# A change to a kernel

A Trainium2 kernel in raw Bass. Each change is traced through the code before it is run; then its result is given, and at the end why.

## The inputs

From the reference program:

~~~python
kernel_name = 'mk_gnn_ffn_d1_gnn_r8_c888c3'
~~~

The reference program's inputs, by name, type and shape:

~~~text
x: float32 [6250, 256]
src: int32 [100000]
dst: int32 [100000]
L0_gnn_W_dis: float32 [16, 256]
L0_ffn_Wr: float32 [256, 8]
L0_ffn_br: float32 [8]
L0_ffn_W1: float32 [8, 256, 256]
L0_ffn_b1: float32 [8, 256]
L0_ffn_g1: float32 [8, 256]
L0_ffn_be1: float32 [8, 256]
L0_ffn_m1: float32 [8, 256]
L0_ffn_v1: float32 [8, 256]
L0_ffn_W2: float32 [8, 256, 256]
L0_ffn_b2: float32 [8, 256]
L0_ffn_g2: float32 [8, 256]
L0_ffn_be2: float32 [8, 256]
L0_ffn_m2: float32 [8, 256]
L0_ffn_v2: float32 [8, 256]
L0_ffn_Wo: float32 [8, 256, 256]
L0_ffn_bo: float32 [8, 256]
~~~

## The kernel

This version passes the check below. Parts that the changes do not touch are left out, as marked.

~~~python
from contextlib import ExitStack
import concourse.bass as bass
from concourse import mybir
from concourse.alu_op_type import AluOpType as ALU
ACT = mybir.ActivationFunctionType
AX = mybir.AxisListType
F32 = mybir.dt.float32
F32R = mybir.dt.float32r
BF16 = mybir.dt.bfloat16
I32 = mybir.dt.int32
DVE_ENGINE = mybir.EngineType.DVE
PE_ENGINE = mybir.EngineType.PE
P = 128
def graph_mixture(nc, x, src, dst, w_dis, wr, br, bn1, bn2, w1, w2, wo, bo, out):
    N, D = x.shape
    E = src.shape[0]
    Q = w_dis.shape[0]
    NE = wr.shape[1]
    KC = D // P
    NB = -(-N // P)
# ... lines 21 to 26 left out
    SB = 8
    UN = 2
    STEPS = -(-(NT + NB - 1) // (SB * UN)) * SB * UN
    NBATCH = STEPS // SB
    SH = STEPS // 2
    ROW = D + Q
    MW = D + 2
# ... lines 34 to 38 left out
    LC = 8
    CH = (NB - 1) // LC
# ... lines 41 to 46 left out
    with top:
        def sem(name):
            return top.enter_context(nc.semaphore(name))
        def sb(ctx, name, shape, dt):
            return ctx.enter_context(nc.sbuf_tensor(name, shape, dt, side="right" if ctx is graph else "left"))
        bank = [top.enter_context(nc.psum_tensor(f"bank{i}", [P, 512], F32)) for i in range(8)]
# ... lines 53 to 62 left out
        dst_step = sb(graph, "dst_step", [P, NBATCH, SB], F32)
        q_parts = sb(graph, "q_parts", [P, NB * 3 * Q], BF16)
        at = sb(graph, "at", [P, NBATCH, SB], I32)
        acc_at, q_at = at[0:1], at[32:33]
        many = sb(graph, "many", [P, 1], I32)
        iota = sb(graph, "iota", [P, P], F32)
        lane = sb(graph, "lane", [P, 1], F32)
        with ExitStack() as pa:
            x_tile = sb(pa, "x_tile", [P, 2, LC, D], F32)
# ... lines 72 to 96 left out
            wd_in = sb(pa, "wd_in", [Q, D], F32)
            wd_t = sb(pa, "wd_t", [P, KC, Q], F32)
# ... lines 99 to 101 left out
            stats = sb(pa, "stats", [P, LC, 6], F32)
            mv = sb(pa, "mv", [P, LC, 2], F32)
            var = sb(pa, "var", [P, LC], F32)
            sd = sb(pa, "sd", [P, LC], F32)
            rstd = sb(pa, "rstd", [P, LC], F32)
            qr = sb(pa, "qr", [P, LC * Q], F32)
            qr2 = sb(pa, "qr2", [P, LC * Q], F32)
# ... lines 109 to 111 left out
            tail_cleared = sem("tail_cleared")
            raw_in = [sem("raw_in0"), sem("raw_in1")]
            hi_done, lo_done = sem("hi_done"), sem("lo_done")
            cleared, consts = sem("cleared"), sem("consts")
            dve_a, act_a, pool_a = sem("dve_a"), sem("act_a"), sem("pool_a")
            n_ready, pref_done = sem("n_ready"), sem("pref_done")
            dprime, sel_ready, sel_used = sem("dprime"), sem("sel_ready"), sem("sel_used")
            evac, rowt_done, rowt_copied, rows_out = sem("evac"), sem("rowt_done"), sem("rowt_copied"), sem("rows_out")
            part_done, bn_var, bn_sd = sem("part_done"), sem("bn_var"), sem("bn_sd")
            var_ready, sd_ready, xn_ready = sem("var_ready"), sem("sd_ready"), sem("xn_ready")
            xt_done, xt_copied, q_done, q_copied = sem("xt_done"), sem("xt_copied"), sem("q_done"), sem("q_copied")
            table_out, xnq_free = [sem("table_out0"), sem("table_out1")], sem("xnq_free")
            def chunks(eng, body, before_last=None):
                with eng.Fori(0, CH // 2) as it:
                    body(it * 2, LC, 0)
                    body(it * 2 + 1, LC, 1)
                if before_last:
                    before_last()
                body(CH, 1, 0)
            block = pa.enter_context(nc.Block())
            @block.sync
            def _(sp):
                sp.wait_ge(cleared, 2)
                for a, t in ((dst, dst_i), (src, src_i)):
                    sp.dma_start(t[:, 0:TC - 1, :], a[0:FULL * P].rearrange("(c p e) -> p c e", p=P, e=P)).then_inc(edges_in, 16)
                    sp.dma_start(t[0:LAST, TC - 1, :], a[FULL * P:(NT - 1) * P].rearrange("(p e) -> p e", e=P)).then_inc(edges_in, 16)
                    sp.dma_start(t[LAST:LAST + 1, TC - 1, 0:ETAIL], a[(NT - 1) * P:E].rearrange("(p e) -> p e", p=1)).then_inc(edges_in, 16)
                sp.dma_start(wd_in[:], w_dis).then_inc(small_in, 16)
                sp.dma_start(wr_sb[:], wr.rearrange("(k p) e -> p k e", p=P)).then_inc(small_in, 16)
                sp.dma_start(br_sb[:], br.partition_broadcast(P)).then_inc(small_in, 16)
                sp.dma_start(bo_sb[:], bo).then_inc(small_in, 16)
                def load_x(c, par):
                    sp.dma_start(x_tile[:, par], x[bass.ds(c * (LC * P), LC * P), :].rearrange("(b p) d -> p b d", p=P)).then_inc(x_in[par], 16)
                load_x(0, 0)
                load_x(1, 1)
                sp.wait_ge(n_ready, 1)
                for n, a in enumerate((*bn1, *bn2)):
                    sp.dma_start(par_in[n], a.rearrange("e (m p) -> (e m) p", p=P)).then_inc(small_in, 16)
                for layer, w in enumerate((w1, w2, wo)):
                    for e in range(NE):
                        n = layer * NE + e
                        if n >= 2:
                            sp.wait_ge(lo_done, n - 1)
                        sp.dma_start(raw[:, n % 2, :].rearrange("p (k h) -> p k h", k=KC),
                                     w[e].rearrange("(k p) h -> p k h", p=P)).then_inc(raw_in[n % 2], 16)
                with sp.Fori(1, CH // 2) as it:
                    for par_ in range(2):
                        sp.wait_ge(xn_ready, it * 2 + par_ - 1)
                        load_x(it * 2 + par_, par_)
                sp.wait_ge(xn_ready, CH - 1)
                sp.wait_ge(tail_cleared, 1)
                sp.dma_start(x_tile[0:TAIL, 0, 0, :], x[(NB - 1) * P:N, :]).then_inc(x_in[0], 16)
                sp.wait_ge(rowt_copied, TC)
                flat = rows_ap.rearrange("k (s e) -> (k s) e", e=P)
                whole = STEPS // P
                sp.dma_start(flat[0:whole * P, :].rearrange("(c p) e -> p c e", p=P), rows_sb[:, 0:whole, :]).then_inc(rows_out, 16)
                sp.dma_start(flat[whole * P:STEPS, :], rows_sb[0:STEPS - whole * P, whole, :]).then_inc(rows_out, 16)
                sp.wait_ge(rows_out, 32)
            @block.gpsimd
            def _(pool):
# ... lines 172 to 177 left out
                nc.gpsimd.affine_select(out=ident[:], in_=ones[:], compare_op=ALU.is_equal, fill=0.0, base=0,
                                        pattern=[[-1, P]], channel_multiplier=1).then_inc(consts, 1)
                nc.gpsimd.affine_select(out=tri[:], in_=ones[:], compare_op=ALU.is_gt, fill=0.0, base=0,
                                        pattern=[[1, P]], channel_multiplier=-1).then_inc(consts, 1)
                nc.gpsimd.iota(iota_s[:], pattern=[[1, STEPS]], base=0, channel_multiplier=0,
                               allow_small_or_imprecise_dtypes=True).then_inc(consts, 1)
                nc.gpsimd.iota(iota[:], pattern=[[1, P]], base=0, channel_multiplier=0,
                               allow_small_or_imprecise_dtypes=True).then_inc(consts, 1)
                nc.gpsimd.iota(lane[:], pattern=[[0, 1]], base=0, channel_multiplier=1,
                               allow_small_or_imprecise_dtypes=True).then_inc(consts, 1)
                for n in range(3 * NE):
                    pool.wait_ge(hi_done, n + 1)
                    nc.gpsimd.tensor_tensor(out=wl[:, n, :], in0=raw[:, n % 2, :], in1=wh[:, n, :].bitcast(F32),
                                            op=ALU.subtract).then_inc(lo_done, 1)
                def body(c, nb, par_):
                    pool.wait_ge(q_copied, c + 1)
                    pool.dma_start(table_ap[bass.ds(c * (LC * P), nb * P), :].rearrange("(b p) r -> p b r", p=P),
                                   xnq[:, par_, 0:nb, :]).then_inc(table_out[par_], 16)
                    pool.wait_ge(table_out[par_], (c - par_) * 8 + 16)
                    pool.sem_inc(xnq_free, 1)
                chunks(pool, body, lambda: [
                    pool.wait_ge(xn_ready, CH - 1),
                    nc.gpsimd.memset(x_tile[:, 0, 0, :], 0.0).then_inc(tail_cleared, 1)])
            @block.scalar
            def _(act):
                for n in range(3 * NE):
                    act.wait_ge(raw_in[n % 2], 16 * (n // 2 + 1))
# ... lines 205 to 218 stand in the diff
                pe.wait_ge(consts, 2)
                pe.wait_ge(n_ready, 1)
                nc.tensor.matmul(bank[6][:, 0:TC], tri[:], npair[:], start=True, stop=True)
                nc.tensor.matmul(bank[6][:, TC:2 * TC], ones[:], npair[:], start=True, stop=True).then_inc(pref_done, 1)
                pe.wait_ge(dprime, 1)
                for c in range(TC):
                    pe.wait_ge(sel_ready, c + 1)
                    for n, lhs in enumerate((src_f[:, c, :], dst_f[:, c, :], t_fs[:, c:c + 1].broadcast_to([P, P]))):
                        for h in range(2):
                            mm = nc.tensor.matmul(bank[2 * n + h][:, 0:SH], lhs, sel[:, h * SH:(h + 1) * SH],
                                                  start=(c == 0), stop=(c == TC - 1))
                    mm.then_inc(sel_used, 1)
                pe.wait_ge(small_in, 16 * 14)
                for n in range(10):
                    nc.tensor.transpose(bank[7][:, n * 2 * NE:(n + 1) * 2 * NE], par_in[n], ident[0:2 * NE, 0:2 * NE])
                for k in range(KC):
                    mm = nc.tensor.transpose(bank[7][:, 160 + k * Q:160 + (k + 1) * Q], wd_in[:, k * P:(k + 1) * P], ident[0:Q, 0:Q])
                mm.then_inc(part_done, 1)
                pe.wait_ge(evac, 1)
                for c in range(TC):
# ... lines 239 to 242 left out
                    nc.tensor.transpose(bank[6 + c % 2][:, 0:P], dclamp[:, c * P:(c + 1) * P], ident[:]).then_inc(rowt_done, 1)
                def body(c, nb, par_):
                    pe.wait_ge(xn_ready, c + 1)
                    for j in range(nb + 1):
                        if j < nb:
                            if j >= 2:
                                pe.wait_ge(xt_copied, c * LC + j - 1)
                            for k in range(KC):
                                mm = nc.tensor.transpose(bank[j % 2][:, k * P:(k + 1) * P], xnq[:, par_, j, k * P:(k + 1) * P], ident[:])
                            mm.then_inc(xt_done, 1)
                        if j >= 1:
                            pe.wait_ge(xt_copied, c * LC + j)
                            for k in range(KC):
                                mm = nc.tensor.matmul(bank[2][:, (j - 1) * Q:j * Q], xt[:, (j - 1) % 2, k * P:(k + 1) * P], wd_t[:, k, :],
                                                      start=(k == 0), stop=(k == KC - 1))
                            mm.then_inc(q_done, 1)
                chunks(pe, body)
            @block.vector
            def _(dve):
                done = [0]
                def link(ins):
                    done[0] += 1
                    ins.then_inc(dve_a, 1)
                    dve.wait_ge(dve_a, done[0])
# ... lines 267 to 289 left out
                for c in range(TC):
                    last = V.tensor_scalar(dst_f[:, c, :], dst_f[:, c, :], t_fm[:, c:c + 1], None, ALU.add)
                last.then_inc(dprime, 1)
                dve.wait_ge(consts, 5)
                for c in range(TC):
# ... lines 295 to 299 left out
                    V.scalar_tensor_tensor(out=sel[:], in0=iota_s[:], scalar=t_st[:, c:c + 1], in1=below[:],
                                           op0=ALU.is_ge, op1=ALU.mult).then_inc(sel_ready, 1)
                dve.wait_ge(sel_used, TC)
                srcv, dstv = (t[:].rearrange("p k s -> p (k s)") for t in (src_step, dst_step))
                atall = at[:].rearrange("p k s -> p (k s)")
                for h in range(2):
                    cols = slice(h * SH, (h + 1) * SH)
                    V.tensor_copy(srcv[:, cols], bank[0 + h][:, 0:SH])
                    V.scalar_tensor_tensor(out=dstv[:, cols], in0=iota_s[:, cols], scalar=-float(P), in1=bank[2 + h][:, 0:SH],
                                           op0=ALU.mult, op1=ALU.add)
                    link(V.tensor_tensor(below[:, cols], iota_s[:, cols], bank[4 + h][:, 0:SH], ALU.add))
                V.tensor_scalar(atall[0:1, :], below[0:1, :], float(NB - 1), float(MW), ALU.min, ALU.mult)
                V.tensor_scalar(atall[32:33, :], below[32:33, :], float(NB - 1), float(3 * Q), ALU.min, ALU.mult)
# ... lines 313 to 315 left out
                V.tensor_copy(par[:].rearrange("p a b -> p (a b)"), bank[7][:, 0:160])
                link(V.tensor_copy(wd_t[:].rearrange("p k q -> p (k q)"), bank[7][:, 160:160 + KC * Q]))
                pv = par[:].rearrange("p (l n) m -> p l n m", l=2)
                V.tensor_scalar(bn_v[:], pv[:, :, 4, :], BN_EPS, None, ALU.add).then_inc(bn_var, 1)
                for c in range(TC):
                    dve.wait_ge(rowt_done, c + 1)
                    V.tensor_copy(rows_sb[:, c, :], bank[6 + c % 2][:, 0:P]).then_inc(rowt_copied, 1)
                per = 8
                base = done[0]
                here = [0, 0]
                def link_c(ins):
# ... lines 327 to 334 stand in the diff
                    link_c(last)
                    V.memset(scan[:, 0:1], 0.0)
                    for j in range(nb):
                        last = V.bn_aggr(mv[:, j, :], stats[:, j, :])
                    link_c(last)
                    V.tensor_scalar(var[:, 0:nb], mv[:, 0:nb, 1], LN_EPS, None, ALU.add).then_inc(var_ready, 1)
                    dve.wait_ge(sd_ready, c + 1)
                    link_c(V.reciprocal(rstd[:, 0:nb], sd[:, 0:nb]))
                    dve.wait_ge(xnq_free, c + 1)
# ... lines 344 to 349 stand in the diff
                    q1 = qr[:, 0:nb * Q].rearrange("p (b q) -> p b q", q=Q)
                    q2 = qr2[:, 0:nb * Q].rearrange("p (b q) -> p b q", q=Q)
                    link_c(V.tensor_copy(qp[:, :, 0, :], qv))
                    link_c(V.tensor_tensor(q1, qv, qp[:, :, 0, :], ALU.subtract))
# ... lines 354 to 362 stand in the diff
                    link2[0] += 1
                    ins.then_inc(dve_a, 1)
                    dve.wait_ge(dve_a, base + link2[0])
                link_e(V.reciprocal(bn_v[:], bn_d[:]))
                link_e(V.tensor_tensor(bn_s[:], pv[:, :, 1, :], bn_v[:], ALU.mult))
                link_e(V.tensor_tensor(bn_c[:], pv[:, :, 0, :], pv[:, :, 3, :], ALU.subtract))
                link_e(V.tensor_tensor(bn_c[:], bn_c[:], bn_s[:], ALU.mult))
                V.tensor_tensor(bn_c[:], bn_c[:], pv[:, :, 2, :], ALU.add)
        acc = sb(top, "acc", [P, NB * MW], F32)
        with ExitStack() as pb:
            rows = sb(pb, "rows", [P, UN * SB * ROW], F32)
            index = sb(pb, "index", [P, UN, SB], I32)
            hot_t = sb(pb, "hot_t", [P, UN, SB * P], BF16)
            hot = sb(pb, "hot", [P, UN, SB, P], F32)
            e_sc = sb(pb, "e_sc", [P, UN, SB], F32)
            msg = sb(pb, "msg", [P, UN, SB, MW], F32)
            rowsv = rows[:].rearrange("p (u s r) -> p u s r", u=UN, s=SB)
            index_ready, gathered = sem("index_ready"), [sem(f"gathered{u}") for u in range(UN)]
            index_used, bc_in = sem("index_used"), [sem(f"bc_in{u}") for u in range(UN)]
            hot_t_ready, qd_done, weights_ready = sem("hot_t_ready"), sem("qd_done"), sem("weights_ready")
# ... lines 383 to 388 stand in the diff
                with sp.Fori(0, ITERS) as it:
                    for u in range(UN):
                        k = it * UN + u
                        sp.wait_ge(qd_done, k + 1)
                        sp.dma_start(hot_t[:, u, :], rows_ap[bass.ds(k, 1), :].rearrange("a e -> (a e)").partition_broadcast(P)
                                     ).then_inc(bc_in[u], 16)
            @block.gpsimd
            def _(pool):
                with pool.Fori(0, ITERS) as it:
                    for u in range(UN):
                        k = it * UN + u
                        pool.wait_ge(scaled, k + 1)
                        nc.gpsimd.tensor_copy(index[:, u, :], src_step[:, bass.ds(k, 1), :].rearrange("p k s -> p (k s)")).then_inc(index_ready, 1)
                        pool.wait_ge(index_ready, k + 1)
                        pool.sem_inc(gather_turn, 1)
                        for s in range(SB):
                            pool.indirect_dma_start(out=rowsv[:, u, s, :], out_offset=None, in_=table_ap,
                                                    in_offset=bass.IndirectOffsetOnAxis(ap=index[:, u, s:s + 1], axis=0)).then_inc(gathered[u], 16)
            @block.tensor
            def _(pe):
                def q_of_destinations(k, u):
                    pe.wait_ge(hot_t_ready, k + 1)
                    pe.wait_ge(weights_ready, k + 1)
                    _, at = nc.values_load_multi_w_load_instructions(
# ... lines 413 to 432 stand in the diff
                with act.Fori(0, ITERS) as it:
                    for u in range(UN):
                        k = it * UN + u
                        act.wait_ge(weights_ready, k + 1 + UN)
                        act.wait_ge(gathered[u], (it + 1) * (16 * SB))
                        for s in range(SB):
                            last = nc.scalar.activation(msg[:, u, s, 0:D], rowsv[:, u, s, 0:D], ACT.Copy,
                                                        scale=msg[:, u, s, D:D + 1]).then_inc(msg_ready, 1)
                        act.wait_ge(msg_ready, k * SB + SB)
                        act.sem_inc(scaled, 1)
            @block.vector
            def _(dve):
                V = nc.vector
                dve.sem_inc(weights_ready, UN)
# ... lines 447 to 484 stand in the diff
            src_c = sb(pg, "src_c", [P, 1], I32)
            dst_c = sb(pg, "dst_c", [P, 1], I32)
            dst_l = sb(pg, "dst_l", [P, 1], F32)
            rows_s = sb(pg, "rows_s", [P, ROW], F32)
            rows_d = sb(pg, "rows_d", [P, ROW], F32)
            msg_g = sb(pg, "msg_g", [P, MW], F32)
            prod_g = sb(pg, "prod_g", [P, Q], F32)
# ... lines 492 to 495 left out
            NGB = NB // BG
            LG = 3 + 2 * NGB
            def tiles(eng, body, before=None):
                value = eng.value_load(many[0:1, 0:1], min_val=0, max_val=1)
                with eng.If(value > 0):
                    if before:
                        before()
                    with eng.Fori(0, NT - 1) as t:
                        body(t, P)
                    body(NT - 1, ETAIL)
            block = pg.enter_context(nc.Block())
            @block.gpsimd
            def _(pool):
                def body(t, ne):
                    pool.wait_ge(g_used, t + 1)
                    pool.sem_inc(g_turn, 1)
                    for a, c in ((src, src_c), (dst, dst_c)):
                        pool.dma_start(c[0:ne, :], a[bass.ds(t * P, ne)].rearrange("(p e) -> p e", e=1)).then_inc(g_idx, 16)
                    pool.wait_ge(g_idx, 32 * t + 32)
                    pool.sem_inc(g_turn, 1)
                    for c, rows_ in ((src_c, rows_s), (dst_c, rows_d)):
                        pool.indirect_dma_start(out=rows_[0:ne, :], out_offset=None, in_=table_ap,
                                                in_offset=bass.IndirectOffsetOnAxis(ap=c[0:ne, :], axis=0)).then_inc(g_rows, 16)
                tiles(pool, body)
            @block.tensor
            def _(pe):
                def body(t, ne):
                    for c in range(NGB):
                        pe.wait_ge(g_hot, t * NGB + c + 1)
                        for j in range(BG):
                            mm = nc.tensor.matmul(bank[j][:, 0:MW], hot_g[0:ne, j, :], msg_g[0:ne, :], start=True, stop=True)
                        mm.then_inc(g_mm, 1)
                tiles(pe, body)
            @block.vector
            def _(dve):
                V = nc.vector
                dve.sem_inc(g_used, 1)
                def body(t, ne):
                    n = [0]
                    def link(ins):
                        n[0] += 1
                        ins.then_inc(g_dve, 1)
                        dve.wait_ge(g_dve, t * LG + n[0] + 1)
                    dve.wait_ge(g_rows, 32 * t + 32)
                    V.tensor_copy(dst_l[0:ne, :], dst_c[0:ne, :])
                    link(V.tensor_tensor(prod_g[0:ne, :], rows_s[0:ne, D:ROW], rows_d[0:ne, D:ROW], ALU.mult))
                    link(V.tensor_reduce(e_g[0:ne, :], prod_g[0:ne, :], AX.X, ALU.add))
                    V.tensor_scalar(msg_g[0:ne, D:D + 1], e_g[0:ne, :], 0.0, None, ALU.max)
                    link(V.tensor_scalar(msg_g[0:ne, D + 1:MW], e_g[0:ne, :], -1.0, 0.0, ALU.mult, ALU.max))
                    link(V.tensor_scalar(msg_g[0:ne, 0:D], rows_s[0:ne, 0:D], msg_g[0:ne, D:D + 1], None, ALU.mult))
                    for c in range(NGB):
                        for j in range(BG):
                            last = V.tensor_scalar(hot_g[0:ne, j, :], iota[0:ne, :], float(j * P), dst_l[0:ne, :], ALU.add, ALU.is_equal)
                        last.then_inc(g_hot, 1)
                        dve.wait_ge(g_mm, t * NGB + c + 1)
                        if c < NGB - 1:
                            link(V.tensor_scalar(dst_l[0:ne, :], dst_l[0:ne, :], -float(BG * P), None, ALU.add))
                        for j in range(BG):
                            a = acc[:, (c * BG + j) * MW:(c * BG + j + 1) * MW]
                            last = V.tensor_tensor(a, a, bank[j][:, 0:MW], ALU.add)
                        link(last)
                    V.memset(e_g[:], 0.0).then_inc(g_used, 1)
                    assert n[0] == LG, (n[0], LG)
                def clear():
                    V.memset(acc[:], 0.0).then_inc(g_dve, 1)
# ... lines 561 to 563 left out
        with ExitStack() as pc:
# ... lines 565 to 605 left out
            block = pc.enter_context(nc.Block())
            @block.sync
            def _(sp):
                def load(g, nb, par):
                    rows_g = bass.ds(g * TOK, nb * P)
                    sp.dma_start(xng[:, 0:nb, :], table_ap[rows_g, 0:D].rearrange("(b p) d -> p b d", p=P)).then_inc(c_in, 16)
                    if nb == GB:
                        sp.dma_start(xg[:], x[rows_g, :].rearrange("(b p) d -> p b d", p=P)).then_inc(c_in, 16)
                    else:
                        sp.dma_start(xg[0:TAIL, 0, :], x[(NB - 1) * P:N, :]).then_inc(c_in, 16)
                def body(g, nb, par, nxt):
                    if nxt:
                        sp.wait_ge(c_xt, g + 1)
                        load(g + 1, nxt, 1 - par)
                    sp.wait_ge(c_gout, 16 * (g + 1))
                    sp.sem_inc(turn, 1)
                    for e in range(NE):
                        sp.wait_ge(split_2, g * 16 + 2 * e + 2)
                        sp.sem_inc(turn, 1)
                        sp.dma_start(gate_bc[:, e % NW, 0:nb * P], gates_ap[e:e + 1, bass.ds(g * TOK, nb * P)].rearrange("a n -> (a n)").partition_broadcast(P)
                                     ).then_inc(c_bc[e % NW], 16)
                groups(sp, load, body)
            @block.gpsimd
            def _(pool):
                def gates_out(g, nb, par):
                    pool.wait_ge(c_gtf, g + 1)
                    pool.dma_start(gates_ap[:, bass.ds(g * TOK, nb * P)], gate_t[:, par, 0:nb * P]).then_inc(c_gout, 16)
                def body(g, nb, par, nxt):
                    if nxt:
                        gates_out(g + 1, nxt, 1 - par)
                    pool.wait_ge(c_fin, g + 3)
                    if nb == GB:
                        pool.dma_start(out[bass.ds(g * TOK, TOK), :].rearrange("(b p) d -> p b d", p=P),
                                       accv[:, bass.ds(g * GB, GB), 0:D]).then_inc(c_out, 16)
                    else:
                        pool.dma_start(out[(NB - 1) * P:N, :], accv[0:TAIL, NB - 1, 0:D]).then_inc(c_out, 16)
# ... lines 642 to 645 left out
            def _(pe):
                M = nc.tensor.matmul
                pe.sem_inc(mm_3, 2)
                pe.sem_inc(c_yt, 1)
                def turn(g, nb, par):
                    pe.wait_ge(c_xhat, g + 1)
                    pe.wait_ge(c_fin, g + 1)
                    for k in range(KC):
                        for j in range(nb):
                            mm = nc.tensor.transpose(bank[6 + k][:, j * P:(j + 1) * P], xg[:, j, k * P:(k + 1) * P], ident[:])
                    mm.then_inc(c_xt, 1)
                def logits(g, nb, par):
                    pe.wait_ge(c_xtf, 2 * (g + 1))
                    for j in range(nb):
                        for k in range(KC):
                            mm = M(bank[6][:, j * NE:(j + 1) * NE], xt_f[:, k, j * P:(j + 1) * P], wr_sb[:, k, :],
                                   start=(k == 0), stop=(k == KC - 1))
                    mm.then_inc(c_lg, 1)
                def turn_gates(g, nb, par):
                    pe.wait_ge(c_gate, g + 1)
                    for j in range(nb):
                        mm = nc.tensor.transpose(bank[7][0:NE, j * P:(j + 1) * P], gate[:, j, :], ident[:])
                    mm.then_inc(c_gt, 1)
# ... lines 669 to 673 left out
                def body(g, nb, par, nxt):
                    T = nb * P
                    def layer_1(e):
                        pe.wait_ge(c_split, g + 1)
                        for m in range(2):
                            pe.wait_ge(relu_1, g * 16 + e * 2 + m + 1)
                            for k in range(KC):
                                mm = three(bank[m][:, 0:T], e, k, m, xh[:, par, k, 0:T], xl[:, par, k, 0:T], k == 0, k == KC - 1)
                            mm.then_inc(mm_1, 1)
                    def layer_2(e):
                        pe.wait_ge(split_1, g * 16 + e * 2 + 2 + 2)
                        for m in range(2):
                            pe.wait_ge(relu_2, g * 16 + e * 2 + m + 1)
                            for k in range(KC):
                                mm = three(bank[2 + m][:, 0:T], NE + e, k, m, h_hi[:, 0, e % 2, k, 0:T], h_lo[:, 0, e % 2, k, 0:T], k == 0, k == KC - 1)
                            mm.then_inc(mm_2, 1)
                    def layer_3(e):
# ... lines 691 to 696 left out
                        for m in range(KC):
                            for k in range(KC):
                                mm = three(bank[4 + m][:, 0:T], 2 * NE + e, k, m, h_hi[:, 1, e % 2, k, 0:T], h_lo[:, 1, e % 2, k, 0:T],
                                           False, e == NE - 1 and k == KC - 1)
                        mm.then_inc(mm_3, 1)
# ... lines 702 to 717 left out
                    for j in range(nb):
                        for m in range(KC):
                            mm = nc.tensor.transpose(bank[6 + j // 2][:, (j % 2 * KC + m) * P:(j % 2 * KC + m + 1) * P],
                                                     y_t[:, m, j * P:(j + 1) * P], ident[:])
                    mm.then_inc(c_yt, 1)
# ... lines 723 to 728 left out
            def _(act):
# ... lines 730 to 733 left out
                def norm(g, nb, par):
                    act.wait_ge(c_var, g + 1)
                    A(sd3[:, 0:nb], var3[:, 0:nb], ACT.Sqrt).then_inc(c_sd, 1)
                def turned(g, nb, par):
                    act.wait_ge(c_xt, g + 1)
                    for k in range(KC):
                        nc.scalar.copy(xt_f[:, k, 0:nb * P], bank[6 + k][:, 0:nb * P]).then_inc(c_xtf, 1)
# ... lines 741 to 743 left out
                def gates(g, nb, par):
# ... lines 745 to 747 left out
                    nc.scalar.copy(gate_t[:, par, 0:nb * P], bank[7][0:NE, 0:nb * P]).then_inc(c_gtf, 1)
                def body(g, nb, par, nxt):
                    T = nb * P
                    def relu(layer, e, mm, ready, split, more):
                        for m in range(2):
                            n = g * 16 + e * 2 + m + 1
                            act.wait_ge(mm, n)
                            act.wait_ge(split, n + more)
                            A(h_f[:, layer, m, 0:T], bank[2 * layer + m][:, 0:T], ACT.Relu,
                              bias=bn_c[:, layer, 2 * e + m:2 * e + m + 1], scale=bn_s[:, layer, 2 * e + m:2 * e + m + 1]).then_inc(ready, 1)
                    for e in range(NE + 1):
                        if e < NE:
                            relu(0, e, mm_1, relu_1, split_1, 0)
                        if e >= 1:
                            relu(1, e - 1, mm_2, relu_2, split_2, C2 - 2)
                        if nxt and e == 2:
                            norm(g + 1, nxt, 1 - par)
                        if nxt and e == 4:
                            turned(g + 1, nxt, 1 - par)
                        if nxt and e == 6:
                            exps(g + 1, nxt, 1 - par)
                        if nxt and e == 8:
                            gates(g + 1, nxt, 1 - par)
                    act.wait_ge(mm_3, (g + 1) * NE + 2)
                    act.wait_ge(c_yt, g + 1)
                    for m in range(KC):
                        nc.scalar.copy(y_t[:, m, 0:T], bank[4 + m][:, 0:T]).then_inc(c_y, 1)
# ... lines 775 to 781 left out
            def _(dve):
                V = nc.vector
                base = [None, 0, 0]
                def link(ins):
                    base[1] += 1
                    ins.then_inc(dve_c, 1)
                    dve.wait_ge(dve_c, base[0] + base[1])
# ... lines 789 to 819 left out
                def norm(g, nb, par):
                    dve.wait_ge(c_sd, g + 1)
                    link(V.reciprocal(rs3[:, 0:nb], sd3[:, 0:nb]))
                    for j in range(nb):
                        last = V.tensor_scalar(xg[:, j, :], accv[:, at_block(g, j), 0:D].rearrange("p b d -> p (b d)"),
                                               mv3[:, j, 0:1], rs3[:, j:j + 1], ALU.subtract, ALU.mult)
                    last.then_inc(c_xhat, 1)
                def split_x(g, nb, par):
                    dve.wait_ge(c_xtf, 2 * (g + 1))
                    T = nb * P
# ... lines 830 to 843 left out
                def body(g, nb, par, nxt):
                    T = nb * P
                    def split_1_(e):
                        for m in range(2):
                            n = g * 16 + e * 2 + m
                            dve.wait_ge(relu_1, n + 3)
                            hi = h_hi[:, 0, e % 2, m, 0:T]
                            link(V.tensor_copy(hi, h_f[:, 0, m, 0:T]))
                            V.tensor_tensor(h_lo[:, 0, e % 2, m, 0:T], h_f[:, 0, m, 0:T], hi.bitcast(F32), ALU.subtract).then_inc(split_1, 1)
                    def split_2_(e):
                        for m in range(2):
                            n = g * 16 + e * 2 + m
                            dve.wait_ge(relu_2, n + 3)
                            if m == 0:
                                dve.wait_ge(c_bc[e % NW], (g * 2 + e // NW + 1) * 16)
                                dve.wait_ge(mm_3, g * NE + e + 1)
                            link(V.tensor_tensor(h_f[:, 1, m, 0:T], h_f[:, 1, m, 0:T], gate_bc[:, e % NW, 0:T], ALU.mult))
                            hi = h_hi[:, 1, e % 2, m, 0:T]
                            link(V.tensor_copy(hi, h_f[:, 1, m, 0:T]))
                            V.tensor_tensor(h_lo[:, 1, e % 2, m, 0:T], h_f[:, 1, m, 0:T], hi.bitcast(F32), ALU.subtract).then_inc(split_2, 1)
                    for e in range(NE + 1):
                        if e < NE:
                            split_1_(e)
                        if e >= 1:
                            split_2_(e - 1)
                        if nxt and e < 3:
                            residual(g + 1, nxt, 1 - par, e)
                        if nxt and e == 3:
                            norm(g + 1, nxt, 1 - par)
                        if nxt and e == 5:
                            split_x(g + 1, nxt, 1 - par)
                        if nxt and e == 6:
                            softmax_1(g + 1, nxt, 1 - par)
                        if nxt and e == 7:
                            softmax_2(g + 1, nxt, 1 - par)
                    dve.wait_ge(c_yt, g + 2)
                    for j in range(nb):
                        a = accv[:, at_block(g, j), 0:D].rearrange("p b d -> p (b d)")
                        last = V.tensor_tensor(a, a, bank[6 + j // 2][:, j % 2 * D:(j % 2 + 1) * D], ALU.add)
                    last.then_inc(c_fin, 1)
# ... lines 884 to 889 left out
                ahead = base[1]
# ... lines 891 to 918 left out
~~~

## The check

Each version is built for the chip and then run in the instruction-level simulator with its race detector on. The run must end, and the outputs must be finite and agree with the reference within bounds. A version can fail by a data race, a semaphore race, a deadlock, NaN or inf, wrong values, a read of memory that it has not written, or a refusal by the build. The simulator fills memory that was never written with NaN and refuses most reads of bytes that still belong to an earlier tile.

## Change 1, to the kernel above

~~~diff
--- before.py
+++ after.py
@@ -205,14 +205,18 @@
                     nc.scalar.copy(wh[:, n, :], raw[:, n % 2, :]).then_inc(hi_done, 1)
                 act.wait_ge(bn_var, 1)
                 nc.scalar.activation(bn_d[:], bn_v[:], ACT.Sqrt).then_inc(bn_sd, 1)
+                def deviations(c):
+                    act.wait_ge(var_ready, c + 1)
+                    nc.scalar.activation(sd[:], var[:], ACT.Sqrt).then_inc(sd_ready, 1)
                 def body(c, nb, par_):
-                    act.wait_ge(var_ready, c + 1)
-                    nc.scalar.activation(sd[:, 0:nb], var[:, 0:nb], ACT.Sqrt).then_inc(sd_ready, 1)
+                    if nb == LC:
+                        deviations(c + 1)
                     for j in range(nb):
                         act.wait_ge(xt_done, c * LC + j + 1)
                         nc.scalar.copy(xt[:, j % 2, :], bank[j % 2][:, 0:KC * P]).then_inc(xt_copied, 1)
                     act.wait_ge(q_done, c * LC + nb)
                     nc.scalar.mul(xnq[:, par_, 0:nb, D:ROW], bank[2][:, 0:nb * Q].rearrange("p (b q) -> p b q", q=Q), 0.25).then_inc(q_copied, 1)
+                deviations(0)
                 chunks(act, body)
             @block.tensor
             def _(pe):
@@ -327,8 +331,7 @@
                     here[1] += 1
                     ins.then_inc(dve_a, 1)
                     dve.wait_ge(dve_a, here[0] + here[1])
-                def body(c, nb, par_):
-                    here[0], here[1] = c * per + base, 0
+                def norm(c, nb, par_):
                     dve.wait_ge(x_in[par_], (c - par_) * 8 + 16)
                     for j in range(nb):
                         last = V.bn_stats(stats[:, j, :], x_tile[:, par_, j, :])
@@ -344,6 +347,7 @@
                     for j in range(nb):
                         last = V.tensor_scalar(xnq[:, par_, j, 0:D], x_tile[:, par_, j, :], mv[:, j, 0:1], rstd[:, j:j + 1], ALU.subtract, ALU.mult)
                     last.then_inc(xn_ready, 1)
+                def split_q(c, nb, par_):
                     dve.wait_ge(q_copied, c + 1)
                     qv = xnq[:, par_, 0:nb, D:ROW]
                     qp = q_parts[:, bass.ds(c * (LC * 3 * Q), nb * 3 * Q)].rearrange("p (b t q) -> p b t q", t=3, q=Q)
@@ -354,9 +358,26 @@
                     link_c(V.tensor_copy(qp[:, :, 1, :], q1))
                     link_c(V.tensor_tensor(q2, q1, qp[:, :, 1, :], ALU.subtract))
                     link_c(V.tensor_copy(qp[:, :, 2, :], q2))
-                    assert here[1] == per, here
-                chunks(dve, body)
-                base += per * (CH + 1)
+                    if nb == 1:
+                        return
+                    assert here[1] % per == 0, here
+                here[0] = base
+                norm(0, LC, 0)
+                base += here[1]
+                with dve.Fori(0, CH // 2 - 1) as it:
+                    here[0], here[1] = it * (2 * per) + base, 0
+                    norm(it * 2 + 1, LC, 1)
+                    split_q(it * 2, LC, 0)
+                    norm(it * 2 + 2, LC, 0)
+                    split_q(it * 2 + 1, LC, 1)
+                base += 2 * per * (CH // 2 - 1)
+                here[0], here[1] = base, 0
+                norm(CH - 1, LC, 1)
+                split_q(CH - 2, LC, 0)
+                norm(CH, 1, 0)
+                split_q(CH - 1, LC, 1)
+                split_q(CH, 1, 0)
+                base += here[1]
                 dve.wait_ge(bn_sd, 1)
                 link2 = [0]
                 def link_e(ins):
@@ -383,6 +404,12 @@
             hot_ready, msg_ready, product, added = sem("hot_ready"), sem("msg_ready"), sem("product"), sem("added")
             gather_turn, cleared_b, dve_b, scaled = sem("gather_turn"), sem("cleared_b"), sem("dve_b"), sem("scaled")
             ITERS = NBATCH // UN
+            def batches(eng, body):
+                with eng.Fori(0, ITERS - 1) as it:
+                    for u in range(UN):
+                        body(it * UN + u, u, True)
+                for u in range(UN):
+                    body((ITERS - 1) * UN + u, u, u < UN - 1)
             block = pb.enter_context(nc.Block())
             @block.sync
             def _(sp):
@@ -413,20 +440,22 @@
                         q_at[:, bass.ds(k, 1), :].rearrange("p k s -> p (k s)"), engines=(PE_ENGINE,), min_val=0,
                         max_val=(NB - 1) * 3 * Q, skip_runtime_bounds_check_because="the block was clamped to NB - 1")
                     for s in range(SB):
-                        mm = nc.tensor.matmul(bank[6 + u][:, s * 3 * Q:(s + 1) * 3 * Q], hot_t[:, u, s * P:(s + 1) * P],
-                                              q_parts[:, bass.ds(at[s], 3 * Q)], start=True, stop=True)
+                        for t in range(3):
+                            mm = nc.tensor.matmul(bank[6 + u][:, s * Q:(s + 1) * Q], hot_t[:, u, s * P:(s + 1) * P],
+                                                  q_parts[:, bass.ds(at[s] + t * Q, Q)], start=(t == 0), stop=(t == 2))
                     mm.then_inc(qd_done, 1)
+                def body(k, u, ahead):
+                    if ahead:
+                        q_of_destinations(k + 1, (u + 1) % UN)
+                    pe.wait_ge(hot_ready, k + 1)
+                    for s in range(SB):
+                        pe.wait_ge(msg_ready, k * SB + s + 1)
+                        pe.wait_ge(added, k * SB + s + 1)
+                        nc.tensor.matmul(bank[s % 4][:, 0:MW], hot[:, u, s, :], msg[:, u, s, :],
+                                         start=True, stop=True).then_inc(product, 1)
                 pe.sem_inc(qd_done, UN)
-                with pe.Fori(0, ITERS) as it:
-                    for u in range(UN):
-                        k = it * UN + u
-                        q_of_destinations(k, u)
-                        pe.wait_ge(hot_ready, k + 1)
-                        for s in range(SB):
-                            pe.wait_ge(msg_ready, k * SB + s + 1)
-                            pe.wait_ge(added, k * SB + s + 1)
-                            nc.tensor.matmul(bank[s % 4][:, 0:MW], hot[:, u, s, :], msg[:, u, s, :],
-                                             start=True, stop=True).then_inc(product, 1)
+                q_of_destinations(0, 0)
+                batches(pe, body)
             @block.scalar
             def _(act):
                 act.sem_inc(scaled, UN)
@@ -447,38 +476,37 @@
                 dve.sem_inc(added, 4)
                 V.memset(acc[:], 0.0).then_inc(cleared_b, 1)
                 dve.wait_ge(cleared_b, 1)
-                PER = 2 * UN
-                with dve.Fori(0, ITERS) as it:
+                def one_hot_t(k, u):
+                    dve.wait_ge(bc_in[u], (k - u) * (16 // UN) + 16)
+                    V.tensor_scalar(hot_t[:, u, :], hot_t[:, u, :], lane[:], None, ALU.is_equal).then_inc(hot_t_ready, 1)
+                def body(k, u, ahead):
                     here = [0]
                     def link(ins):
                         here[0] += 1
                         ins.then_inc(dve_b, 1)
-                        dve.wait_ge(dve_b, it * PER + here[0])
-                    for u in range(UN):
-                        k = it * UN + u
-                        dve.wait_ge(bc_in[u], (it + 1) * 16)
-                        V.tensor_scalar(hot_t[:, u, :], hot_t[:, u, :], lane[:], None, ALU.is_equal).then_inc(hot_t_ready, 1)
-                        V.tensor_tensor(hot[:, u], iota[:].unsqueeze(1).broadcast_to([P, SB, P]),
-                                        dst_step[:, bass.ds(k, 1), :].rearrange("p k s -> p (k s)").unsqueeze(2).broadcast_to([P, SB, P]),
-                                        ALU.is_equal).then_inc(hot_ready, 1)
-                        dve.wait_ge(qd_done, k + 1 + UN)
-                        dve.wait_ge(gathered[u], (it + 1) * (16 * SB))
-                        qq = msg[:, u, :, 0:3 * Q]
-                        link(V.tensor_tensor(qq.rearrange("p s (t q) -> p s t q", t=3),
-                                             bank[6 + u][:, 0:SB * 3 * Q].rearrange("p (s t q) -> p s t q", s=SB, t=3),
-                                             rowsv[:, u, :, D:ROW].unsqueeze(2).broadcast_to([P, SB, 3, Q]), ALU.mult))
-                        link(V.tensor_reduce(e_sc[:, u, :], qq, AX.X, ALU.add))
-                        V.tensor_scalar(msg[:, u, :, D], e_sc[:, u, :], 0.0, None, ALU.max)
-                        V.tensor_scalar(msg[:, u, :, D + 1], e_sc[:, u, :], -1.0, 0.0, ALU.mult, ALU.max).then_inc(weights_ready, 1)
-                        _, at = nc.values_load_multi_w_load_instructions(
-                            acc_at[:, bass.ds(k, 1), :].rearrange("p k s -> p (k s)"), engines=(DVE_ENGINE,), min_val=0,
-                            max_val=(NB - 1) * MW, skip_runtime_bounds_check_because="the block was clamped to NB - 1")
-                        for s in range(SB):
-                            dve.wait_ge(product, k * SB + s + 1)
-                            a = acc[:, bass.ds(at[s], MW)]
-                            dve.wait_ge(added, k * SB + s + 4)
-                            V.tensor_tensor(a, a, bank[s % 4][:, 0:MW], ALU.add).then_inc(added, 1)
-                    assert here[0] == 2 * UN
+                        dve.wait_ge(dve_b, k * 2 + here[0])
+                    dve.wait_ge(qd_done, k + 1 + UN)
+                    dve.wait_ge(gathered[u], (k - u) * (16 * SB // UN) + 16 * SB)
+                    qq = msg[:, u, :, 0:Q]
+                    link(V.tensor_tensor(qq, bank[6 + u][:, 0:SB * Q].rearrange("p (s q) -> p s q", s=SB), rowsv[:, u, :, D:ROW], ALU.mult))
+                    link(V.tensor_reduce(e_sc[:, u, :], qq, AX.X, ALU.add))
+                    V.tensor_scalar(msg[:, u, :, D], e_sc[:, u, :], 0.0, None, ALU.max)
+                    V.tensor_scalar(msg[:, u, :, D + 1], e_sc[:, u, :], -1.0, 0.0, ALU.mult, ALU.max).then_inc(weights_ready, 1)
+                    if ahead:
+                        one_hot_t(k + 1, (u + 1) % UN)
+                    V.tensor_tensor(hot[:, u], iota[:].unsqueeze(1).broadcast_to([P, SB, P]),
+                                    dst_step[:, bass.ds(k, 1), :].rearrange("p k s -> p (k s)").unsqueeze(2).broadcast_to([P, SB, P]),
+                                    ALU.is_equal).then_inc(hot_ready, 1)
+                    _, at = nc.values_load_multi_w_load_instructions(
+                        acc_at[:, bass.ds(k, 1), :].rearrange("p k s -> p (k s)"), engines=(DVE_ENGINE,), min_val=0,
+                        max_val=(NB - 1) * MW, skip_runtime_bounds_check_because="the block was clamped to NB - 1")
+                    for s in range(SB):
+                        dve.wait_ge(product, k * SB + s + 1)
+                        a = acc[:, bass.ds(at[s], MW)]
+                        dve.wait_ge(added, k * SB + s + 4)
+                        V.tensor_tensor(a, a, bank[s % 4][:, 0:MW], ALU.add).then_inc(added, 1)
+                one_hot_t(0, 0)
+                batches(dve, body)
         with ExitStack() as pg:
             BG = 7
             assert NB % BG == 0
~~~

### Trace

1. The diff, hunk by hunk.
 - ACT, phase a: `deviations(c)` takes over the `var_ready` wait and the Sqrt, now over all of `sd[:]`, `var[:]`. It runs once before the loop with 0 and then at the head of each full-size body with `c + 1`.
 - DVE, phase a: `body` becomes `norm(c)` (up to `xn_ready`) and `split_q(c)` (from the `q_copied` wait). The order is norm(0), then norm(1), split(0), norm(2), split(1) and so on. Counter `dve_a` is rebased.
 - Phase b: helper `batches` peels the last pair of batches.
 - PE, phase b: three accumulating matmuls of Q columns in banks 6 and 7 replace one of 3Q columns, and `q_of_destinations` runs one batch ahead.
 - DVE, phase b: `one_hot_t` runs one batch ahead, `msg[..., 0:Q]` replaces `0:3*Q`, `hot` is built later, and wait values use `k`.

2. Sqrt over all 8 columns at the tail: are `var[:, 1:8]` written? `norm(CH, 1, 0)` writes only `var[:, 0:1]`, but `norm(CH - 1, LC, 1)` wrote all eight earlier on DVE. They hold finite values, and nothing later reads `sd[:, 1:8]`. Does the next var write race with ACT's read? norm(c) waits `sd_ready >= c + 1` before its reciprocal, so norm(c+1) writes `var` after that Sqrt. The overwrite of `sd` by deviations(c+1) needs `var_ready >= c + 2`, which DVE raises after `link_c(V.reciprocal(...))` of c. Both directions are closed.

3. `dve_a` counts. norm has three `link_c` calls (stats, aggr, reciprocal). split_q has copy, subtract, copy, subtract, copy, so five, which makes 8 = `per`. After norm(0), base grows by 3. Each loop trip issues 3+5+3+5 = 16 = `2 * per`, and the assertion sees 8 and 16. The peeled part sees 3, 8, 11, 16 and then 21 with the early return. Total: 3 + 16·(CH/2−1) + 21 = 8·CH + 8, equal to the old `per * (CH + 1)`. The counts agree.

4. Sizes. `NB % 7 == 0` is asserted and `chunks` covers `CH * 8 + 1` blocks with CH even. NB = 49, CH = 6 fits, and the argument below holds for any even CH. With CH = 6 the DVE loop has two trips: norm 1 to 4 and split 0 to 3. After it come norm(5), split(4), norm(6), split(5), split(6). Each chunk appears once.

5. `xnq` reuse: does split(0) read `xnq[:, 0, :, D:ROW]` before chunk 2 overwrites it? ACT's mul for chunk 2 follows `q_done` of chunk 2, which follows `xn_ready >= 3`, which norm(2) raises. Split(0), with its reads of `qv` linked, precedes norm(2) on DVE. For parity 1, split(1) precedes norm(3). The order stands.

6. First trips, ACT against DVE. DVE norm(0) raises `var_ready` to 1, ACT's deviations(0) passes, and norm(0) ends with `xn_ready` 1. ACT body(0) begins with deviations(1) and needs `var_ready >= 2`. DVE norm(1) needs `x_in[1] >= 16`, which `load_x(1, 1)` gives with no dependence on ACT. `var_ready` becomes 2 before norm(1) reaches its `xnq_free` wait. ACT then copies the transposes of chunk 0, raises `q_copied` to 1, and DVE's split(0) proceeds.

7. A middle trip. ACT body(2) needs `var_ready >= 4`, from norm(3). That needs x chunk 3, whose load waits `sp.wait_ge(xn_ready, it * 2 + par_ - 1)` = 2 with it=1, par_=1. `xn_ready` 2 came from norm(1). On DVE norm(3) follows split(1), which needs `q_copied >= 2` from ACT body(1), and that needs only deviations(2). The chain ends.

8. The last full chunk, c = CH−1 = 5. ACT body(5, LC, 1) has `nb == LC`, so it starts with deviations(6), which does `act.wait_ge(var_ready, 7)`. The seventh `var_ready` comes only from norm(6, 1, 0), whose first line is `dve.wait_ge(x_in[par_], (c - par_) * 8 + 16)`, here `x_in[0] >= 64`. Loads of chunks 0, 2 and 4 give 48. The fourth increment is the tail load `x[(NB - 1) * P:N, :]`.

9. What does the tail load wait for? SP executes `sp.wait_ge(xn_ready, CH - 1)`, which norm(4) satisfies, and then `sp.wait_ge(tail_cleared, 1)`. `tail_cleared` is raised by the Pool memset inside the `before_last` lambda. `chunks` calls `before_last()` only after the whole Fori, so after Pool's body(5).

10. Pool body(5) begins with `pool.wait_ge(q_copied, c + 1)` = 6. The sixth `q_copied` is raised by ACT's mul at the end of body(5). That mul stands behind deviations(6) on the same engine. Could it go ahead? The wait belongs to ACT's own stream, and the Trainium skill's PSUM page says that ScalarE's queue is strict FIFO, so the later mul cannot pass the blocked wait and Sqrt.

11. The cycle is then: ACT waits `var_ready` 7 → DVE norm(6) waits `x_in[0]` 64 → SP waits `tail_cleared` 1 → Pool waits `q_copied` 6 → ACT. Does another writer break it? In the printed code `x_in[0]` rises only in `load_x` and in the tail load, `tail_cleared` only in the lambda, and `q_copied` only in the mul. The old ACT body waited only `var_ready >= c + 1`, so chunk 5 finished before the tail was needed, which is why the cycle is new. The left-out Pool lines 172 to 177 come before the setup work, and the memset has its one printed place.

12. Does an error come earlier? The new DVE order at that point is norm(5), split(4), norm(6). Split(4) needs `q_copied` 5, from ACT body(4), whose deviations(5) needs norm(5). That is met. Nothing in steps 2 to 7 races before the cycle.

13. Phase b, briefly. PE q(k+1) needs `weights_ready >= k + 2`, which with the start of 2 means weights of k−1, so bank 6+u' has been read. DVE raises `hot_t_ready` k+2 before `hot_ready` k+1, and weights k needs q(k), issued earlier, and the gathers of batch k: no cycle. Each three-matmul group closes before the next opens in that bank, so clearing written bits does not lose a partial sum. The slice `at[s] + 2*Q` with width Q ends within `NB * 3 * Q`. `hot` is rewritten after all products of k−2. `(k - u) * 8 + 16` equals `(it + 1) * 16`, and the gathered form likewise gives `(it + 1) * 128`. The operands are ordinary SBUF and PSUM forms. No fault shows here.

14. Weighing: the four-engine cycle in steps 8 to 11 holds on every schedule, lies in phase a, and comes before all of phase b. The forecast is that the run stops with ACT, DVE, SP and Pool waiting on each other at the tail chunk.

Verdict before the run: it deadlocks (chance of passing: 3 in 100).

### Result

The version deadlocked.

~~~text
DeadlockException: Deadlock detected!
simulate(): machine quiescent with 23 timeline(s) still parked — deadlock:
  core 0 I-1015: parked on SemWait { wait: SyncWait { sync_type: semaphore, id: 102, ant_name: Some("x_in0"), wait_mode: sem_ge_imm, wait_value: Some(64), wait_reg: None }, receive_overhead_ns: 7 }
  core 0 I-153: parked on SemWait { wait: SyncWait { sync_type: semaphore, id: 104, ant_name: Some("tail_cleared"), wait_mode: sem_ge_imm, wait_value: Some(1), wait_reg: None }, receive_overhead_ns: 0 }
  core 0 I-366: parked on SemWait { wait: SyncWait { sync_type: semaphore, id: 126, ant_name: Some("var_ready"), wait_mode: sem_ge_reg, wait_value: None, wait_reg: Some("Activation_tmp_363") }, receive_overhead_ns: 8 }
  core 0 I-581: parked on SemWait { wait: SyncWait { sync_type: semaphore, id: 130, ant_name: Some("xt_copied"), wait_mode: sem_ge_reg, wait_value: None, wait_reg: Some("PE_tmp_578") }, receive_overhead_ns: 29 }
[cut]
~~~

## Trying a fix

Steps 8 to 11 found this cycle. The message shows DVE parked at `x_in0` 64, SP at `tail_cleared` 1 and ACT at `var_ready`. `deviations(c + 1)` in ACT's last full body set it off. The `xt_copied` wait is PE's consequence; the rest of the list is cut.

~~~diff
--- before.py
+++ after.py
@@ -196,7 +196,12 @@
                     pool.wait_ge(table_out[par_], (c - par_) * 8 + 16)
                     pool.sem_inc(xnq_free, 1)
-                chunks(pool, body, lambda: [
-                    pool.wait_ge(xn_ready, CH - 1),
-                    nc.gpsimd.memset(x_tile[:, 0, 0, :], 0.0).then_inc(tail_cleared, 1)])
+                with pool.Fori(0, CH // 2 - 1) as it:
+                    body(it * 2, LC, 0)
+                    body(it * 2 + 1, LC, 1)
+                pool.wait_ge(xn_ready, CH - 1)
+                nc.gpsimd.memset(x_tile[:, 0, 0, :], 0.0).then_inc(tail_cleared, 1)
+                body(CH - 2, LC, 0)
+                body(CH - 1, LC, 1)
+                body(CH, 1, 0)
             @block.scalar
             def _(act):
~~~

Beyond Pool's bodies 0 to CH - 3, `tail_cleared` now needs only `xn_ready` CH - 1, raised by `norm(CH - 2, LC, 0)` after its reads of `x_tile[:, 0]`. Pool has by then served chunks 0 to CH - 3, enough for that norm's `xnq_free` wait, so ACT's look-ahead stays and the cycle opens. The peeled Pool loop still covers every chunk once. The main risk is a fault in phase b, never yet reached; its counts recount cleanly, so passing is likely. Chance of passing: 86 in 100.

The patched version passed the check.

The run confirms that the cycle is open and that phase b, first reached here, passes; the patched version was not run on a chip. It cures the fault: `tail_cleared` no longer needs chunk CH - 1's `q_copied`, and ACT keeps its look-ahead. Only Pool's use of `before_last` goes. The forecast's "enough for that norm's `xnq_free` wait" assumes a starting count of at least 1, from left-out lines, since CH - 2 served chunks alone fall one short.

## Why change 1 failed

The rule comes from the code: each engine's stream stops at an unmet wait, so nothing that an awaited increment depends on may stand behind that wait in the same stream. A chip would hang too (not run); the hang page names unsatisfiable waits as a usual cause. Before the change, ACT waited for `var_ready` of its own chunk only, so chunk 5's mul never stood behind the tail.

The trace in hindsight. The forecast was right, and steps 8 to 11 decided it. Recounted: `dve_a` gives 3 + 16·2 + 21 = 56 = 8·7, and chunk 3's load waits for `xn_ready` 2. Step 4 took CH = 6 as a fit to the printed constraints; the printed wait value confirms it. Steps 5 to 7 leave aside the starting value of `xnq_free`, which stands in left-out lines. The first result settles that the run gets as far as the tail. It did not test step 13's clearance of phase b, but the patched version carries the same phase b and passes.

To carry over. When one engine's wait is moved a chunk ahead of its remaining work, follow the awaited increment back through every producer, and look especially at the tail, where a clear or load may depend on the work now held behind that wait.
